# Single additive mask constant and a rebalanced Vector/Scalar schedule in the hypergraph-attention layer

A Trainium2 kernel in raw Bass, reviewed for correctness before it was run.

## The reference

~~~python
import numpy as np
import jax
import jax.numpy as jnp
def _softmax(x, axis=-1):
    return jax.nn.softmax(x, axis=axis)
def _gelu(x):
    return jax.nn.gelu(x, approximate=True)
def _silu(x):
    return jax.nn.silu(x)
def _sigmoid(x):
    return jax.nn.sigmoid(x)
def _layernorm(x, axis=-1, eps=1e-05):
    m = jnp.mean(x, axis=axis, keepdims=True)
    v = jnp.var(x, axis=axis, keepdims=True)
    return (x - m) / jnp.sqrt(v + eps)
def _scatter_add(tgt, idx, src, axis=0):
    return tgt.at[idx].add(src)
def _segment_sum(src, seg, n):
    return jax.ops.segment_sum(src, seg, n)
kernel_name = 'mk_adj_resnorm_d2_adj_r2_51872e'
def setup_inputs(seed: int=0):
    np.random.seed(seed)
    _w = jnp.asarray
    def _rec_inputs():
        import jax
        import jax.numpy as jnp
        _gk = jax.random.key(seed)
        x = -0.000929 + 1 * jax.random.normal(jax.random.fold_in(_gk, 1), (8, 1024, 64), jnp.float32)
        _a = jax.random.bernoulli(jax.random.fold_in(_gk, 2), 0.00195312, (1024, 1024))
        _a = jnp.logical_or(_a, jnp.swapaxes(_a, -1, -2))
        _a = jnp.logical_or(_a, jnp.eye(1024, dtype=bool))
        _af = _a.astype(jnp.float32)
        adj = _af
        return (x, adj)
    x, adj = _rec_inputs()
    def _L0_gnn_setup():
        import jax, jax.numpy as jnp
        import numpy as np
        NEG = -1000000000.0
        key = jax.random.key(seed)
        ks = jax.random.split(key, 14)
        B, N, E, NF, NH = (8, 1024, 64, 64, 64)
        x = jax.random.normal(ks[0], (B, N, NF), dtype=jnp.float32)
        base = jax.nn.one_hot(jax.random.randint(ks[1], (N,), 0, E), E, dtype=jnp.float32)
        extra = (jax.random.uniform(ks[2], (N, E)) < 0.03).astype(jnp.float32)
        H = jnp.clip(base + extra, 0.0, 1.0)
        adj = (jax.random.uniform(ks[3], (N, N)) < 0.01).astype(jnp.float32)
        adj = jnp.clip(adj + jnp.eye(N, dtype=jnp.float32), 0.0, 1.0)
        s_in = 1.0 / np.sqrt(NF)
        s_h = 1.0 / np.sqrt(NH)
        W = jax.random.normal(ks[4], (NF, NH), dtype=jnp.float32) * s_in
        W_ind = jax.random.normal(ks[5], (NF, NH), dtype=jnp.float32) * s_in
        a_node = jax.random.normal(ks[6], (NH,), dtype=jnp.float32) * s_h
        a_gn = jax.random.normal(ks[7], (NH,), dtype=jnp.float32) * s_h
        a_ge = jax.random.normal(ks[8], (NH,), dtype=jnp.float32) * s_h
        fcW = jax.random.normal(ks[9], (NH, 2 * NH), dtype=jnp.float32) * s_h
        fcb = jnp.zeros((2 * NH,), dtype=jnp.float32)
        av = jax.random.normal(ks[10], (2 * NH,), dtype=jnp.float32) / np.sqrt(2 * NH)
        return {'x': x, 'H': H, 'adj': adj, 'nhid': NH, 'W': W, 'W_ind': W_ind, 'a_node': a_node, 'a_gn': a_gn, 'a_ge': a_ge, 'fcW': fcW, 'fcb': fcb, 'av': av}
    _L0_gnn_all = _L0_gnn_setup()
    _L0_gnn_in = {k: v for k, v in _L0_gnn_all.items() if k in ('H', 'W', 'W_ind', 'a_node', 'a_gn', 'a_ge', 'fcW', 'fcb', 'av')}
    del _L0_gnn_all
    def _L1_gnn_setup():
        import jax, jax.numpy as jnp
        import numpy as np
        NEG_INF = -1e+16
        def gat_layer(x, graph, W, b):
            h = x @ W
            s = jnp.einsum('bnd,bmd->bnm', h, h) * graph
            s = jnp.where(s == 0.0, NEG_INF, s)
            a = jax.nn.softmax(s, axis=2)
            return jnp.einsum('bnm,bmd->bnd', a, h) + b
        key = jax.random.key(seed)
        k1, k2, k3, k4, k5, k6 = jax.random.split(key, 6)
        B, N, C_IN, HID, HEADS, C_OUT = (16, 512, 64, 128, 8, 64)
        flow_x = jax.random.normal(k1, (B, N, C_IN), dtype=jnp.float32)
        graph = jax.random.randint(k2, (N, N), 0, 2).astype(jnp.float32)
        Wh = jax.random.normal(k3, (HEADS, C_IN, HID), dtype=jnp.float32)
        bh = jax.random.normal(k4, (HEADS, HID), dtype=jnp.float32)
        W_out = jax.random.normal(k5, (HID * HEADS, C_OUT), dtype=jnp.float32)
        b_out = jax.random.normal(k6, (C_OUT,), dtype=jnp.float32)
        return {'flow_x': flow_x, 'graph': graph, 'Wh': Wh, 'bh': bh, 'W_out': W_out, 'b_out': b_out}
    _L1_gnn_all = _L1_gnn_setup()
    _L1_gnn_in = {k: v for k, v in _L1_gnn_all.items() if k in ('Wh', 'bh', 'W_out', 'b_out')}
    del _L1_gnn_all
    return {'x': x, 'adj': adj, 'L0_gnn_H': _L0_gnn_in['H'], 'L0_gnn_W': _L0_gnn_in['W'], 'L0_gnn_W_ind': _L0_gnn_in['W_ind'], 'L0_gnn_a_node': _L0_gnn_in['a_node'], 'L0_gnn_a_gn': _L0_gnn_in['a_gn'], 'L0_gnn_a_ge': _L0_gnn_in['a_ge'], 'L0_gnn_fcW': _L0_gnn_in['fcW'], 'L0_gnn_fcb': _L0_gnn_in['fcb'], 'L0_gnn_av': _L0_gnn_in['av'], 'L1_gnn_Wh': _L1_gnn_in['Wh'], 'L1_gnn_bh': _L1_gnn_in['bh'], 'L1_gnn_W_out': _L1_gnn_in['W_out'], 'L1_gnn_b_out': _L1_gnn_in['b_out']}
def reference(x, adj, L0_gnn_H, L0_gnn_W, L0_gnn_W_ind, L0_gnn_a_node, L0_gnn_a_gn, L0_gnn_a_ge, L0_gnn_fcW, L0_gnn_fcb, L0_gnn_av, L1_gnn_Wh, L1_gnn_bh, L1_gnn_W_out, L1_gnn_b_out):
    import jax
    import jax.numpy as jnp
    def _L0_gnn_ref(x, H, adj, nhid, W, W_ind, a_node, a_gn, a_ge, fcW, fcb, av):
        import jax, jax.numpy as jnp
        import numpy as np
        NEG = -1000000000.0
        h = x @ W
        maskEN = H.T
        s = jax.nn.leaky_relu(h @ a_node, 0.2)
        logits = jnp.where(maskEN[None, :, :] > 0, s[:, None, :], NEG)
        alpha = jax.nn.softmax(logits, axis=-1)
        agg = jnp.einsum('ben,bnf->bef', alpha, h)
        beta = jax.nn.sigmoid((h @ a_gn)[:, None, :] + (agg @ a_ge)[:, :, None])
        all_he = beta[..., None] * h[:, None, :, :] + (1.0 - beta[..., None]) * agg[:, :, None, :]
        deg = jnp.maximum(adj.sum(-1), 1.0)[:, None]
        industry = jnp.einsum('nm,bmf->bnf', adj / deg, x @ W_ind)
        all_he = jax.nn.elu(all_he)
        he = jax.nn.elu(agg)
        def attn_scores(f):
            return jnp.tanh(f @ fcW + fcb) @ av
        se = attn_scores(he)
        logits2 = jnp.where(H[None, :, :] > 0, se[:, None, :], NEG)
        coefs1 = jax.nn.softmax(logits2, axis=-1)
        g = jnp.einsum('bne,benf->bnf', coefs1, all_he)
        pair = jnp.stack([industry, g], axis=2)
        coefs2 = jax.nn.softmax(attn_scores(pair), axis=-1)
        out = jnp.einsum('bnk,bnkf->bnf', coefs2, pair)
        return out
    def _L1_gnn_ref(flow_x, graph, Wh, bh, W_out, b_out):
        import jax, jax.numpy as jnp
        import numpy as np
        NEG_INF = -1e+16
        def gat_layer(x, graph, W, b):
            h = x @ W
            s = jnp.einsum('bnd,bmd->bnm', h, h) * graph
            s = jnp.where(s == 0.0, NEG_INF, s)
            a = jax.nn.softmax(s, axis=2)
            return jnp.einsum('bnm,bmd->bnd', a, h) + b
        heads = jax.vmap(lambda W, b: gat_layer(flow_x, graph, W, b))(Wh, bh)
        H, B, N, D = heads.shape
        cat = jnp.moveaxis(heads, 0, 2).reshape(B, N, H * D)
        x = jax.nn.leaky_relu(cat, negative_slope=0.01)
        out = gat_layer(x, graph, W_out, b_out)
        return jax.nn.leaky_relu(out, negative_slope=0.01)
    x = _layernorm(x + _L0_gnn_ref(x, L0_gnn_H, adj, 64, L0_gnn_W, L0_gnn_W_ind, L0_gnn_a_node, L0_gnn_a_gn, L0_gnn_a_ge, L0_gnn_fcW, L0_gnn_fcb, L0_gnn_av), axis=-1)
    x = _layernorm(x + _L1_gnn_ref(x, adj, L1_gnn_Wh, L1_gnn_bh, L1_gnn_W_out, L1_gnn_b_out), axis=-1)
    return x
_drawn_inputs = setup_inputs
def setup_inputs(seed=0):
    import zlib
    import numpy as np
    out = dict(_drawn_inputs(seed))
    spreads = {'L0_gnn_fcb': (0.0, 0.8)}
    factors = {'L0_gnn_a_ge': 3.797, 'L1_gnn_b_out': 7.49}
    for name, (base, spread) in spreads.items():
        noise = np.random.default_rng([zlib.crc32(name.encode()), seed]).standard_normal(out[name].shape)
        drawn = base * np.exp(spread * noise) if base else spread * noise
        out[name] = jnp.asarray(drawn.astype(out[name].dtype))
    for name, factor in factors.items():
        out[name] = (out[name] * factor).astype(out[name].dtype)
    return out
~~~

## The kernel before

This version passed the check below.

Parts that the change does not touch are left out, as marked.

~~~python
from contextlib import ExitStack
import concourse.bass as bass
from concourse import mybir
ALU = mybir.AluOpType
ACT = mybir.ActivationFunctionType
AX = mybir.AxisListType
F32 = mybir.dt.float32
F16 = mybir.dt.float16
BF16 = mybir.dt.bfloat16
P = 128
B, N, F = 8, 1024, 64
E = 64
NT = N // P
HEADS, HID = 8, 128
HALF = 512
K2 = E // 2
OFF_EDGE = 1.0e9
OFF_GRAPH = -float(2 ** 53)
EPS = 1e-5
BIG = 3.0e38
class Net:
    pass
def setup(nc, g, s):
    with ExitStack() as ctx:
        def sb(name, shape, dt=F32):
            return ctx.enter_context(nc.sbuf_tensor(name, shape, dt))
        def sem(name):
            return ctx.enter_context(nc.semaphore(name))
        ps = ctx.enter_context(nc.psum_tensor("ps_setup", [P, 8, HALF], F32))
# ... lines 30 to 49 left out
        WEIGHTS = 15
        with nc.Block() as block:
            @block.sync
            def _(sp):
# ... lines 54 to 70 left out
                for t in range(NT):
                    sp.dma_start(adj[:, t, :], g.adj[t * P:(t + 1) * P, :]).then_inc(loaded_adj[t], 16)
            @block.gpsimd
            def _(pool):
                nc.gpsimd.memset(s.ident[:, :], 0.0).then_inc(zeroed, 1)
                pool.wait_ge(zeroed, 1)
                nc.gpsimd.affine_select(out=s.ident[:, :], in_=s.ident[:, :], compare_op=ALU.not_equal, fill=1.0,
# ... lines 78 to 81 left out
                nc.gpsimd.tensor_tensor(x_lo[:, :, :, :], s.X[:, :, :].rearrange("p (b t) f -> p t b f", b=B), x_hi[:, :, :, :],
                                        ALU.subtract).then_inc(x_lo_ready, 1)
            @block.vector
            def _(dve):
                dve.wait_ge(ident_ready, 1)
                nc.vector.tensor_copy(s.ident16[:, :], s.ident[:, :]).then_inc(stacked, 1)
                nc.vector.tensor_tensor(s.twice[:, :], s.ident[:, 0:F], s.ident[:, F:P], ALU.add).then_inc(stacked, 1)
                dve.wait_ge(stacked, 2)
                nc.vector.tensor_copy(
                    s.pick[:, :, :, :],
                    s.twice[:, :].rearrange("p (j k) -> p k j", j=2).unsqueeze(3).broadcast_to([P, K2, 2, F])).then_inc(stacked, 1)
                dve.wait_ge(loaded_x, 16)
                nc.vector.tensor_copy(x_hi[:, :, :, :], s.X[:, :, :].rearrange("p (b t) f -> p t b f", b=B)).then_inc(x_hi_ready, 1)
                dve.wait_ge(loaded_w, 16 * WEIGHTS)
                nc.vector.tensor_copy(s.w_hi[:, :, :], wh[:, :, :]).then_inc(wa_ready, 1)
                dve.wait_ge(wa_ready, 1)
                nc.vector.tensor_tensor(s.w_lo[:, :, :], wh[:, :, :], s.w_hi[:, :, :], ALU.subtract).then_inc(stacked, 1)
                nc.vector.tensor_copy(s.wout_hi[:, :, :], wout[:, :, :]).then_inc(wout_ready, 1)
                dve.wait_ge(wout_ready, 1)
                nc.vector.tensor_tensor(s.wout_lo[:, :, :], wout[:, :, :], s.wout_hi[:, :, :], ALU.subtract).then_inc(stacked, 1)
                nc.vector.tensor_copy(s.anode[:, :], cols[:, 0:1].broadcast_to([F, E])).then_inc(stacked, 1)
                nc.vector.tensor_copy(s.agn[:, :], cols[:, 1:2].broadcast_to([F, P])).then_inc(stacked, 1)
                nc.vector.tensor_copy(s.age[:, :], cols[:, 2:3]).then_inc(stacked, 1)
                nc.vector.tensor_copy(s.av[:, :], avc[:, 0:1].broadcast_to([P, P])).then_inc(stacked, 1)
                nc.vector.tensor_scalar(s.nav[:, :], avc[:, 0:1].broadcast_to([P, F]), -1.0, None, ALU.mult).then_inc(stacked, 1)
                nc.vector.tensor_scalar(s.mask[:, :, :], hrow[:, :, :], 0.0, None, ALU.is_gt).then_inc(mask_ready, 1)
                dve.wait_ge(mask_ready, 1)
                nc.vector.tensor_scalar(s.off[:, :, :], s.mask[:, :, :], 1.0, OFF_EDGE, ALU.subtract, ALU.mult).then_inc(stacked, 1)
                dve.wait_ge(whT_psum, 1)
                nc.vector.tensor_copy(whT[:, :, :, :],
                                      ps[:, 0, :].rearrange("p (h f) -> p h f", h=HEADS).unsqueeze(2).broadcast_to([P, HEADS, 2, F])
                                      ).then_inc(whT_ready, 1)
                dve.wait_ge(maskT_psum, 1)
                nc.vector.tensor_copy(s.maskT[:, :], ps[0:E, 4:6, :].rearrange("p a n -> p (a n)")).then_inc(maskT_ready, 1)
                dve.wait_ge(maskT_ready, 1)
                nc.vector.tensor_scalar(s.offT[:, :], s.maskT[:, :], 1.0, OFF_EDGE, ALU.subtract, ALU.mult).then_inc(stacked, 1)
                dve.wait_ge(gram_psum, 1)
                gp = ps[:, 1:3, :].rearrange("p a n -> p (a n)")
                nc.vector.tensor_copy(s.gram[:, :], gp).then_inc(gram_hi, 1)
                dve.wait_ge(gram_hi, 1)
                nc.vector.tensor_tensor(s.gram[F:P, :], gp[F:P, :], s.gram[F:P, :], ALU.subtract).then_inc(gram_hi, 1)
                for t in range(NT):
                    dve.wait_ge(loaded_adj[t], 16)
                    nc.vector.tensor_scalar(s.offgraph[:, t, :], adj[:, t, :], 0.0, OFF_GRAPH, ALU.is_equal, ALU.mult).then_inc(stacked, 1)
                dve.wait_ge(deg_psum, 1)
                nc.vector.tensor_scalar(rdeg[:, :], ps[:, 4:6, :].rearrange("p a n -> p (a n)"), 1.0, None, ALU.max).then_inc(deg_floor, 1)
                dve.wait_ge(deg_floor, 1)
                nc.vector.reciprocal(rdeg[:, :], rdeg[:, :]).then_inc(rdeg_ready, 1)
                dve.wait_ge(rdeg_ready, 1)
                for c in range(B // 2):
                    dve.wait_ge(mean_psum, c + 1)
                    a = 2 * (c % 2)
                    nc.vector.tensor_tensor(s.meanT[:, c, :], ps[:, a:a + 2, :].rearrange("p a n -> p (a n)"), rdeg[:, :],
                                            ALU.mult).then_inc(mean_ready, 1)
            @block.scalar
            def _(act):
                for t in range(NT):
                    act.wait_ge(loaded_adj[t], 16)
                    nc.scalar.copy(adj16[:, t, :], adj[:, t, :]).then_inc(adj16_ready, 1)
                for m in range(NT):
                    act.wait_ge(adjT_psum, m + 1)
                    nc.scalar.copy(adjT[:, m, :].bitcast(F32), ps[:, 6 + m % 2, :]).then_inc(adjT_ready, 1)
            @block.tensor
            def _(pe):
                pe.wait_ge(ident_ready, 1)
                pe.wait_ge(loaded_w, 16 * WEIGHTS)
                for h in range(HEADS):
                    last = nc.tensor.transpose(ps[:, 0, h * F:(h + 1) * F], wh[0:F, h, :], s.ident[0:F, 0:F])
                last.then_inc(whT_psum, 1)
                pe.wait_ge(mask_ready, 1)
                for t in range(NT):
                    last = nc.tensor.transpose(ps[0:E, 4 + t // 4, (t % 4) * P:(t % 4 + 1) * P], s.mask[:, t, :], s.ident[:, :])
                last.then_inc(maskT_psum, 1)
                pe.wait_ge(whT_ready, 1)
                for h in range(HEADS):
                    w = whT[:, h, :, :].rearrange("p j f -> p (j f)")
                    last = nc.tensor.matmul(ps[:, 1 + h // 4, (h % 4) * P:(h % 4 + 1) * P], w, w, start=True, stop=True)
                last.then_inc(gram_psum, 1)
                pe.wait_ge(adj16_ready, NT)
                for m in range(NT):
                    if m >= 2:
# ... lines 163 to 167 left out
                def columns(a, lhsT, m, start, stop):
                    for half in range(2):
                        last = nc.tensor.matmul(ps[:, a + half, :], lhsT, adjT[:, m, half * HALF:(half + 1) * HALF], start=start, stop=stop)
                    return last
                pe.wait_ge(maskT_ready, 1)
                pe.wait_ge(adjT_ready, NT)
                pe.wait_ge(zeroed, 3)
# ... lines 175 to 186 left out
def layer0(nc, s):
    with ExitStack() as ctx:
        def sb(name, shape, dt=F32):
            return ctx.enter_context(nc.sbuf_tensor(name, shape, dt))
        def sem(name):
            return ctx.enter_context(nc.semaphore(name))
        ps = ctx.enter_context(nc.psum_tensor("ps_layer0", [P, 8, HALF], F32))
        def banks(a, rows=P):
            return ps[0:rows, a:a + 2, :].rearrange("p a n -> p (a n)")
        GATES, COEFS, SUMS, MISC = 0, 2, 4, 6
        BUFS, BUFS_W = 4, 8
        LAG_W, LAG_MERGE, LAG_SUM = 3, 4, 6
# ... lines 199 to 208 left out
        r64, e64, ur, heT, thf = (sb("l0_relu", [F, E]), sb("l0_exp", [F, E]), sb("l0_u_plus_relu", [F, E]),
                                  sb("l0_heT", [F, E]), sb("l0_tanh", [P, E]))
        l2, cmx, csum, crec = sb("l0_logits", [P, NT, E]), sb("l0_c_max", [P, NT]), sb("l0_c_sum", [P, NT]), sb("l0_c_rec", [P, NT])
        cd, cT, cob = sb("l0_c_twice", [P, NT, 2, E]), sb("l0_cT_twice", [P, N]), sb("l0_c_rest", [E, N])
        cb = z
        mb, gT, iT = sb("l0_mean", [F, N]), sb("l0_gT", [F, N]), sb("l0_indT", [F, N])
        t1, t2, sg = al, h2[:, :, :].rearrange("p t f -> p (t f)"), xT
        gate_ps, gated, relu_rdy, exp_rdy, added, coef_ps, weighted, merged, summed = (
            sem(n) for n in ("gate_ps", "gated", "relu_rdy", "exp_rdy", "added", "coef_ps", "weighted", "merged", "summed"))
        names = ("xb_rdy mean_rdy leaked masked sh_rdy al_exp arec_rdy al_rdy aggc_rdy r_rdy e_rdy ur_rdy he_rdy "
                 "be_rdy bhi_rdy bst_rdy l2b l2m l2c l2_exp l2s l2r cd_rdy chi_rdy cst_rdy cb_rdy cob_rdy "
                 "gT_rdy df_rdy sg_rdy dfs_rdy o_rdy").split()
        S = {n: sem("l0_" + n) for n in names}
        misc_full, misc_free = sem("l0_misc_full"), sem("l0_misc_free")
        PREP = "xT h2T s h2 alT agg q fc se p cT cbB".split()
        TAIL = "ind fi fg d oT".split()
        BOTH = "ind xT h2T s h2 alT fi agg q fc se p fg cT d cbB oT".split()
        class Phase:
            def __init__(self, b, pair, par, base, run=True, prev=True, prep=True, tail=True):
                self.b, self.pair, self.par, self.base, self.run, self.prev, self.prep, self.tail = b, pair, par, base, run, prev, prep, tail
                order = BOTH if prep and tail else PREP if prep else TAIL
# ... lines 230 to 249 left out
        with nc.Block() as block:
            @block.sync
            def _(sp):
                def fetch_x(n):
                    sp.dma_start(xb[:, :, :], s.X[:, bass.ds(n * NT, NT), :]).then_inc(S["xb_rdy"], 16)
                def slot(ph, k):
                    if ph.prep and k == 0:
# ... lines 257 to 259 left out
                    if ph.run and k == 12:
                        if ph.tail:
                            sp.wait_ge(misc_full, ph.use["ind"] + 1)
                        rows = slice(ph.par * F, ph.par * F + F)
                        sp.dma_start(mb[:, :], s.meanT[rows, bass.ds(ph.pair, 1), :].rearrange("p o n -> p (o n)")).then_inc(S["mean_rdy"], 16)
                in_order(sp, slot)
            @block.gpsimd
            def _(pool):
                def slot(ph, k):
                    i = K2 * ph.b + k
                    late = ph.lagging(k, LAG_MERGE)
                    if late and merged_into(late[0]):
                        j, b, _ = late
                        pool.wait_ge(weighted, K2 * b + j + 1)
                        w = rb[:, j % BUFS_W, :]
                        nc.gpsimd.tensor_tensor(w, w, rb[:, (j - 1) % BUFS_W, :], ALU.add).then_inc(merged, 1)
                    if ph.run:
                        pool.wait_ge(exp_rdy, i + 1)
                        r = rb[:, k % BUFS_W, :]
                        nc.gpsimd.tensor_tensor(r, r, vb[:, k % BUFS, :], ALU.add).then_inc(added, 1)
                in_order(pool, slot)
            @block.scalar
            def _(act):
                def slot(ph, k):
                    b, use, i = ph.b, ph.use, K2 * ph.b + k
                    if ph.run:
                        v, r = vb[:, k % BUFS, :], rb[:, k % BUFS_W, :]
                        act.wait_ge(gated, i + 1)
                        if ph.reused(k, BUFS_W):
                            act.wait_ge(summed, i - BUFS_W + 1)
                        nc.scalar.activation(r, v, ACT.Relu, bias=nagg[:, ph.par, k:k + 1], scale=-1.0).then_inc(relu_rdy, 1)
                        act.wait_ge(relu_rdy, i + 1)
                        nc.scalar.activation(v, r, ACT.Exp, scale=-1.0).then_inc(exp_rdy, 1)
                    def full(name):
                        act.wait_ge(misc_full, use[name] + 1)
                    if ph.tail:
                        if k == 0:
                            full("ind")
                            nc.scalar.copy(iT[:, :], banks(MISC, F)).then_inc(misc_free, 1)
                        if k == 12:
                            full("fi")
# ... lines 301 to 304 left out
                        if k == 26:
                            full("d")
                            nc.scalar.activation(sg[:, :], banks(MISC, F), ACT.Tanh, scale=0.5).then_inc(misc_free, 1)
                    if ph.prep:
                        if k == 2:
                            full("xT")
                            nc.scalar.copy(xT[:, :], banks(MISC, F)).then_inc(misc_free, 1)
                        if k == 4:
                            full("h2T")
                            nc.scalar.copy(h2T[:, 1 - ph.par, :], banks(MISC)).then_inc(misc_free, 1)
                        if k == 6:
                            full("s")
                            nc.scalar.copy(z[:, :], banks(MISC, E)).then_inc(misc_free, 1)
                        if k == 8:
                            full("h2")
                            nc.scalar.copy(h2[:, :, :].rearrange("p t f -> p (t f)"), banks(MISC)).then_inc(misc_free, 1)
                            act.wait_ge(S["sh_rdy"], b + 2)
                            nc.scalar.activation(al[0:E, :], al[0:E, :], ACT.Exp, bias=nmx[:, 0:1], scale=-1.0,
                                                 accum_out=asum[:, 0:1]).then_inc(S["al_exp"], 1)
                        if k == 14:
                            act.wait_ge(misc_free, use["agg"] + 1)
                            nc.scalar.activation(r64[:, :], aggT[:, 0, :], ACT.Relu, scale=-1.0).then_inc(S["r_rdy"], 1)
                            act.wait_ge(S["r_rdy"], b + 2)
                            nc.scalar.activation(e64[:, :], r64[:, :], ACT.Exp, scale=-1.0).then_inc(S["e_rdy"], 1)
                        if k == 16:
                            full("fc")
                            nc.scalar.activation(thf[:, :], ps[:, MISC, 0:E], ACT.Tanh, bias=s.fcb[:, 0:1]).then_inc(misc_free, 1)
                        if k == 20:
                            full("p")
                            nc.scalar.activation(beta[:, :], banks(MISC), ACT.Tanh, bias=qh[:, 0:1], scale=0.5).then_inc(misc_free, 1)
                            act.wait_ge(S["l2c"], b + 2)
                            nc.scalar.activation(l2[:, :, :], l2[:, :, :], ACT.Exp).then_inc(S["l2_exp"], 1)
                        if k == 24:
                            full("cT")
                            nc.scalar.copy(cT[:, :], banks(MISC)).then_inc(misc_free, 1)
                in_order(act, slot)
            @block.vector
            def _(dve):
                def slot(ph, k):
                    b, use, i = ph.b, ph.use, K2 * ph.b + k
                    if ph.run:
                        dve.wait_ge(gate_ps, i + 1)
                        if ph.reused(k, BUFS):
                            dve.wait_ge(added, i - BUFS + 1)
                        nc.vector.scalar_tensor_tensor(out=vb[:, k % BUFS, :], in0=h2T[:, ph.par, :], scalar=aggc[:, ph.par, k:k + 1],
                                                       in1=banks(GATES), op0=ALU.subtract, op1=ALU.mult).then_inc(gated, 1)
                    late = ph.lagging(k, LAG_W)
                    if late:
# ... lines 353 to 356 left out
                    if ph.prev and k == LAG_SUM - 1:
                        dve.wait_ge(summed, K2 * b)
                        nc.vector.scalar_tensor_tensor(out=gT[:, :], in0=banks(SUMS, F), scalar=-1.0, in1=glin[:, 1 - ph.par, :],
                                                       op0=ALU.add, op1=ALU.add).then_inc(S["gT_rdy"], 1)
                    if ph.tail:
                        finish(ph, k)
                    if ph.prep:
                        prepare(ph, k)
                def finish(ph, k):
                    b, use = ph.b, ph.use
                    if k == 28:
                        dve.wait_ge(misc_free, use["d"] + 1)
                        nc.vector.tensor_tensor(iT[:, :], iT[:, :], gT[:, :], ALU.subtract).then_inc(S["df_rdy"], 1)
                        nc.vector.tensor_scalar(sg[:, :], sg[:, :], 0.5, 0.5, ALU.mult, ALU.add).then_inc(S["sg_rdy"], 1)
                    if k == 29:
                        dve.wait_ge(S["df_rdy"], b)
                        dve.wait_ge(S["sg_rdy"], b)
                        nc.vector.tensor_tensor(sg[:, :], sg[:, :], iT[:, :], ALU.mult).then_inc(S["dfs_rdy"], 1)
                        dve.wait_ge(S["dfs_rdy"], b)
                        nc.vector.tensor_tensor(sg[:, :], sg[:, :], gT[:, :], ALU.add).then_inc(S["o_rdy"], 1)
                    if k == 31:
                        dve.wait_ge(misc_full, use["oT"] + 1)
                        rows = s.X[:, bass.ds((b - 1) * NT, NT), :]
                        nc.vector.tensor_tensor(rows, ps[:, MISC, :].rearrange("p (t f) -> p t f", t=NT), rows, ALU.add).then_inc(misc_free, 1)
                def prepare(ph, k):
                    b, use, nxt = ph.b, ph.use, 1 - ph.par
                    def step(name):
                        dve.wait_ge(S[name], b + 2)
                    def full(name):
                        dve.wait_ge(misc_full, use[name] + 1)
                    if k == 7:
                        dve.wait_ge(misc_free, use["s"] + 1)
                        nc.vector.scalar_tensor_tensor(out=al[0:E, :], in0=z[:, :], scalar=0.2, in1=z[:, :], op0=ALU.mult,
                                                       op1=ALU.max).then_inc(S["leaked"], 1)
                        step("leaked")
                        nc.vector.tensor_tensor(z[:, :], al[0:E, :], s.maskT[:, :], ALU.mult).then_inc(S["masked"], 1)
                    if k == 8:
                        step("masked")
                        dve.nop(nofuse=True)
                        nc.vector.tensor_tensor_reduce(al[0:E, :], z[:, :], s.offT[:, :], -1.0, BIG, ALU.add, ALU.min,
                                                       nmx[:, 0:1]).then_inc(S["sh_rdy"], 1)
                    if k == 10:
                        step("al_exp")
                        nc.vector.reciprocal(arec[:, :], asum[:, :]).then_inc(S["arec_rdy"], 1)
                        step("arec_rdy")
                        nc.vector.tensor_scalar(al[0:E, :], al[0:E, :], arec[:, 0:1], None, ALU.mult).then_inc(S["al_rdy"], 1)
                    if k == 11:
                        full("alT")
                        nc.vector.tensor_copy(alT[:, :, :].rearrange("p t e -> p (t e)"), ps[:, MISC, :]).then_inc(misc_free, 1)
                    if k == 13:
                        full("agg")
                        nc.vector.tensor_copy(agg[:, :], ps[0:E, MISC, 0:F])
                        nc.vector.tensor_copy(aggc[0:F, nxt, :], ps[0:F, MISC + 1, 0:K2])
                        nc.vector.tensor_copy(aggc[F:P, nxt, :], ps[F:P, MISC + 1, K2:E]).then_inc(S["aggc_rdy"], 1)
                        nc.vector.tensor_copy(aggT[:, :, :], ps[0:F, MISC + 1, 0:E].unsqueeze(1).broadcast_to([F, 2, E])).then_inc(misc_free, 1)
                        step("aggc_rdy")
                        nc.vector.tensor_scalar(nagg[:, nxt, :], aggc[:, nxt, :], -1.0, None, ALU.mult)
                    if k == 15:
                        full("q")
                        nc.vector.tensor_scalar(qh[:, :], ps[:, MISC, 0:1], 0.5, None, ALU.mult).then_inc(misc_free, 1)
                        step("e_rdy")
                        nc.vector.tensor_tensor(ur[:, :], aggT[:, 0, :], r64[:, :], ALU.add).then_inc(S["ur_rdy"], 1)
                        step("ur_rdy")
                        nc.vector.scalar_tensor_tensor(out=heT[:, :], in0=e64[:, :], scalar=-1.0, in1=ur[:, :], op0=ALU.add,
                                                       op1=ALU.add).then_inc(S["he_rdy"], 1)
                    if k == 18:
                        full("se")
                        nc.vector.tensor_tensor(l2[:, :, :], ps[:, MISC, 0:E].unsqueeze(1).broadcast_to([P, NT, E]), s.mask[:, :, :],
                                                ALU.mult).then_inc(misc_free, 1)
                        dve.wait_ge(misc_free, use["se"] + 1)
                        nc.vector.tensor_tensor(l2[:, :, :], l2[:, :, :], s.off[:, :, :], ALU.add).then_inc(S["l2b"], 1)
                    if k == 19:
                        step("l2b")
                        nc.vector.tensor_reduce(cmx[:, :], l2[:, :, :], AX.X, ALU.max).then_inc(S["l2m"], 1)
                        step("l2m")
                        nc.vector.tensor_tensor(l2[:, :, :], l2[:, :, :], cmx[:, :].unsqueeze(2).broadcast_to([P, NT, E]),
                                                ALU.subtract).then_inc(S["l2c"], 1)
                    if k == 21:
                        dve.wait_ge(misc_free, use["p"] + 1)
                        nc.vector.tensor_scalar(beta[:, :], beta[:, :], 0.5, 0.5, ALU.mult, ALU.add).then_inc(S["be_rdy"], 1)
                        step("be_rdy")
                        nc.vector.tensor_copy(bst[:, nxt, :], beta[:, :]).then_inc(S["bhi_rdy"], 1)
                    if k == 22:
                        step("l2_exp")
                        nc.vector.tensor_reduce(csum[:, :], l2[:, :, :], AX.X, ALU.add).then_inc(S["l2s"], 1)
                        step("l2s")
                        nc.vector.reciprocal(crec[:, :], csum[:, :]).then_inc(S["l2r"], 1)
                        step("l2r")
                        nc.vector.tensor_tensor(cd[:, :, 0, :], l2[:, :, :], crec[:, :].unsqueeze(2).broadcast_to([P, NT, E]), ALU.mult)
                    if k == 23:
                        nc.vector.tensor_tensor(cd[:, :, 1, :], l2[:, :, :], crec[:, :].unsqueeze(2).broadcast_to([P, NT, E]),
                                                ALU.mult).then_inc(S["cd_rdy"], 1)
                    if k == 24:
                        step("bhi_rdy")
                        nc.vector.tensor_tensor(bst[F:P, nxt, :], beta[F:P, :], bst[F:P, nxt, :], ALU.subtract).then_inc(S["bst_rdy"], 1)
                    if k == 25:
                        dve.wait_ge(misc_free, use["cT"] + 1)
                        nc.vector.tensor_tensor(cb[:, :], cT[0:E, :], beta[0:E, :], ALU.mult).then_inc(S["cb_rdy"], 1)
                        nc.vector.tensor_copy(cst[:, nxt, :], cT[:, :]).then_inc(S["chi_rdy"], 1)
                    if k == 26:
                        step("cb_rdy")
                        nc.vector.tensor_tensor(cob[:, :], cT[0:E, :], cb[:, :], ALU.subtract).then_inc(S["cob_rdy"], 1)
                    if k == 27:
                        step("chi_rdy")
                        nc.vector.tensor_tensor(cst[F:P, nxt, :], cT[F:P, :], cst[F:P, nxt, :], ALU.subtract).then_inc(S["cst_rdy"], 1)
                    if k == 30:
                        full("cbB")
                        nc.vector.tensor_tensor(glin[:, nxt, :], banks(MISC, F), h2T[0:F, nxt, :], ALU.mult).then_inc(misc_free, 1)
                in_order(dve, slot)
            @block.tensor
            def _(pe):
# ... lines 468 to 474 left out
                def slot(ph, k):
                    b, i = ph.b, K2 * ph.b + k
                    if ph.run:
                        if k == 0:
                            pe.wait_ge(S["bst_rdy"], b + 1)
                        if not (isinstance(i, int) and i == 0):
                            pe.wait_ge(gated, i)
                        wide(GATES, pick(k), bst[:, ph.par, :]).then_inc(gate_ps, 1)
                    late = ph.lagging(k, LAG_W)
                    if late:
                        j, b_late, par = late
                        if j == 0:
                            pe.wait_ge(S["cst_rdy"], b + 1)
                        if j > 0 or ph.prev:
                            pe.wait_ge(weighted, K2 * b_late + j)
                        wide(COEFS, pick(j), cst[:, par, :]).then_inc(coef_ps, 1)
                    late = ph.lagging(k, LAG_SUM)
                    if late:
                        j, b_late, _ = late
                        if j == 0:
                            pe.wait_ge(S["cob_rdy"], b + 1)
                            if ph.prev:
                                pe.wait_ge(S["gT_rdy"], b)
                            pe.nop(nofuse=True)
                            wide(SUMS, agg[:, :], cob[:, :], stop=False, rows=F)
# ... lines 500 to 519 left out
                def finish(ph, k):
                    b = ph.b
                    if k == 0:
                        pe.wait_ge(S["mean_rdy"], 16 * b)
                        freed(ph, "ind")
                        wide(MISC, s.wind[:, :], mb[:, :], rows=F).then_inc(misc_full, 1)
                    if k == 12:
                        freed(ph, "fi")
                        wide(MISC, s.fcw[:, :], iT[:, :]).then_inc(misc_full, 1)
                    if k == 22:
                        pe.wait_ge(S["gT_rdy"], b)
                        freed(ph, "fg")
                        wide(MISC, s.fcw[:, :], gT[:, :]).then_inc(misc_full, 1)
                    if k == 26:
                        freed(ph, "d")
# ... lines 535 to 539 left out
                    if k == 30:
                        pe.wait_ge(S["o_rdy"], b)
                        freed(ph, "oT")
                        for t in range(NT):
                            last = nc.tensor.transpose(ps[:, MISC, t * F:(t + 1) * F], sg[:, t * P:(t + 1) * P], s.ident[0:F, 0:F])
                        last.then_inc(misc_full, 1)
                def prepare(ph, k):
                    b, nxt = ph.b, 1 - ph.par
                    def step(name):
                        pe.wait_ge(S[name], b + 2)
                    if k == 2:
                        pe.wait_ge(S["xb_rdy"], 16 * (b + 2))
                        freed(ph, "xT")
                        transposed(xb)
# ... lines 554 to 556 left out
                    if k == 6:
                        freed(ph, "s")
                        wide(MISC, s.anode[:, :], h2T[0:F, nxt, :], rows=E).then_inc(misc_full, 1)
                    if k == 8:
                        freed(ph, "h2")
# ... lines 562 to 589 left out
                    if k == 20:
                        freed(ph, "p")
                        wide(MISC, s.agn[:, :], h2T[0:F, nxt, :]).then_inc(misc_full, 1)
                    if k == 24:
                        step("cd_rdy")
# ... lines 595 to 604 left out
def norm(nc, s, name):
    with ExitStack() as ctx:
        def sb(n, shape, dt=F32):
            return ctx.enter_context(nc.sbuf_tensor(f"{name}_{n}", shape, dt))
        def sem(n):
            return ctx.enter_context(nc.semaphore(f"{name}_{n}"))
        T = B * NT
# ... lines 612 to 616 left out
        with nc.Block() as block:
            @block.vector
            def _(dve):
                nc.vector.tensor_reduce(mean[:, :], s.X[:, :, :], AX.X, ALU.add).then_inc(summed, 1)
                dve.wait_ge(summed, 1)
                nc.vector.tensor_scalar(mean[:, :], mean[:, :], 1.0 / F, None, ALU.mult).then_inc(meaned, 1)
# ... lines 623 to 638 left out
def layer1(nc, s, out):
    with ExitStack() as ctx:
        def sb(name, shape, dt=F32):
            return ctx.enter_context(nc.sbuf_tensor(name, shape, dt))
        def pb(name, shape, dt=F32):
            return ctx.enter_context(nc.psum_tensor(name, shape, dt))
        def sem(name):
            return ctx.enter_context(nc.semaphore(name))
# ... lines 647 to 684 left out
        USE_END = use_switch(B - 1) + 3
# ... lines 686 to 706 left out
        with nc.Block() as block:
# ... lines 708 to 1022 left out
            def _(dve):
# ... lines 1024 to 1102 left out
                def scale(b):
                    rows = s.X[:, b * NT:(b + 1) * NT, :]
                    nc.vector.tensor_tensor(rows, rows, var_all[:, b * NT:(b + 1) * NT].unsqueeze(2).broadcast_to([P, NT, F]),
                                            ALU.mult).then_inc(normed, 1)
                def body(q, src, nxt, extra):
                    for t in range(NT):
                        keep(q, t)
# ... lines 1110 to 1114 left out
                class Steps:
# ... lines 1116 to 1121 left out
                    def head_0(self, b, q, after_out):
# ... lines 1123 to 1132 left out
                        body(q, head[0], True, extra)
                    def head_h(self, b, q, h, par):
                        use = use_head(b, h)
                        def extra(t):
# ... lines 1137 to 1191 left out
            def _(pool):
                def lo(q, t):
# ... lines 1194 to 1196 left out
                    pool.wait_ge(hi_done, i + 1)
                    nc.gpsimd.tensor_tensor(pl[:, t % 4, :], pbuf[:, t % 4, :], ph[:, t % 4, :], ALU.subtract).then_inc(lo_done, 1)
                def split_z(n, q):
                    pool.wait_ge(z_ready, q + 1)
                    pool.nop(nofuse=True)
                    nc.gpsimd.tensor_scalar(zs[:, :, 0, :], zf[:, :, :], 1.0, 0.0, ALU.mult, ALU.add).then_inc(z_hi, 1)
                    pool.wait_ge(z_hi, n + 1)
                    nc.gpsimd.tensor_tensor(zs[:, :, 1, :], zf[:, :, :], zs[:, :, 0, :], ALU.subtract).then_inc(z_split, 1)
                def split_cat(n, h, half):
                    pool.wait_ge(cat_ready, 2 * n + half + 1)
                    nc.gpsimd.tensor_tensor(cat_part(1, h, half), catf[:, half, :], cat_part(0, h, half), ALU.subtract).then_inc(cat_split, 1)
                def body(q, nxt, extra):
                    for t in range(NT):
                        if t + 2 < NT:
# ... lines 1211 to 1214 left out
                class Steps:
# ... lines 1216 to 1219 left out
                    def head_0(self, b, q, after_out):
# ... lines 1221 to 1223 left out
                        body(q, True, extra)
                    def head_h(self, b, q, h, par):
                        def extra(t):
                            if t == 1:
# ... lines 1228 to 1256 left out
def build(nc, g, out):
    with ExitStack() as ctx:
        def sb(name, shape, dt=F32):
            return ctx.enter_context(nc.sbuf_tensor(name, shape, dt))
        s = Net()
        s.X = sb("x_all", [P, B * NT, F])
        s.meanT, s.wind = sb("neighbours_meanT", [P, B // 2, N]), sb("w_ind", [F, F])
        s.offgraph = sb("off_graph", [P, NT, N], BF16)
        s.ident, s.ident16, s.ones = sb("ident", [P, P]), sb("ident16", [P, P], F16), sb("ones", [P, F])
        s.twice, s.pick = sb("twice", [P, F]), sb("pick_edge", [P, K2, 2, F], F16)
        s.w2, s.fcw, s.fcb = sb("w_twice", [F, P]), sb("fcw", [F, P]), sb("fcb", [P, 1])
        s.anode, s.agn, s.age = sb("a_node", [F, E]), sb("a_gn", [F, P]), sb("a_ge", [F, 1])
        s.av, s.nav = sb("av", [P, P]), sb("minus_av", [P, F])
        s.mask, s.off = sb("mask", [P, NT, E]), sb("off_edge", [P, NT, E])
        s.maskT, s.offT = sb("maskT", [E, N]), sb("off_edgeT", [E, N])
        s.w_hi, s.w_lo = sb("w_hi", [P, HEADS, HID], F16), sb("w_lo", [P, HEADS, HID], F16)
        s.gram = sb("gram", [P, HEADS * P], F16)
        s.wout_hi, s.wout_lo = sb("wout_hi", [P, HEADS, F], F16), sb("wout_lo", [P, HEADS, F], F16)
        s.bh, s.bout = sb("bh", [P, HEADS]), sb("bout", [P, F])
        setup(nc, g, s)
        layer0(nc, s)
        norm(nc, s, "norm0")
        layer1(nc, s, out)
_INS = {"x": "x", "adj": "adj", "L0_gnn_H": "H", "L0_gnn_W": "W", "L0_gnn_W_ind": "W_ind", "L0_gnn_a_node": "a_node",
        "L0_gnn_a_gn": "a_gn", "L0_gnn_a_ge": "a_ge", "L0_gnn_fcW": "fcW", "L0_gnn_fcb": "fcb", "L0_gnn_av": "av",
        "L1_gnn_Wh": "Wh", "L1_gnn_bh": "bh", "L1_gnn_W_out": "W_out", "L1_gnn_b_out": "b_out"}
def kernel(**inputs):
# ... lines 1284 to 1289 left out
    for name, short in _INS.items():
        a = _np.ascontiguousarray(inputs[name])
        arrays[f"in_{name}"] = a
        g.__dict__[short] = nc.dram_tensor(f"in_{name}", a.shape, _mybir.dt.from_np(a.dtype), kind="ExternalInput").ap()
    out = nc.dram_tensor("out", (B, N, F), F32, kind="ExternalOutput").ap()
# ... lines 1295 to 1298 left out
~~~

## The change

The change drops the 0/1 masks and builds the edge offsets directly as `-2**53` or zero. One add then masks a logit, because fp32 absorbs any small score into the constant. It moves three elementwise passes (the alpha scaling and the copies into `bst` and `cst`) from the Vector engine to the Scalar engine. It also subtracts `gT` from `iT` earlier in the phase and folds the sigmoid's half-and-shift into two fused instructions, so the Vector engine issues fewer instructions per phase.

~~~diff
--- before.py
+++ after.py
@@ -13,10 +13,9 @@
 NT = N // P
 HEADS, HID = 8, 128
 HALF = 512
 K2 = E // 2
-OFF_EDGE = 1.0e9
-OFF_GRAPH = -float(2 ** 53)
+OFF = float(2 ** 53)
 EPS = 1e-5
 BIG = 3.0e38
 class Net:
     pass
@@ -103,27 +102,23 @@
                 nc.vector.tensor_copy(s.agn[:, :], cols[:, 1:2].broadcast_to([F, P])).then_inc(stacked, 1)
                 nc.vector.tensor_copy(s.age[:, :], cols[:, 2:3]).then_inc(stacked, 1)
                 nc.vector.tensor_copy(s.av[:, :], avc[:, 0:1].broadcast_to([P, P])).then_inc(stacked, 1)
                 nc.vector.tensor_scalar(s.nav[:, :], avc[:, 0:1].broadcast_to([P, F]), -1.0, None, ALU.mult).then_inc(stacked, 1)
-                nc.vector.tensor_scalar(s.mask[:, :, :], hrow[:, :, :], 0.0, None, ALU.is_gt).then_inc(mask_ready, 1)
-                dve.wait_ge(mask_ready, 1)
-                nc.vector.tensor_scalar(s.off[:, :, :], s.mask[:, :, :], 1.0, OFF_EDGE, ALU.subtract, ALU.mult).then_inc(stacked, 1)
+                nc.vector.tensor_scalar(s.off[:, :, :], hrow[:, :, :], 0.0, -OFF, ALU.is_le, ALU.mult).then_inc(mask_ready, 1)
                 dve.wait_ge(whT_psum, 1)
                 nc.vector.tensor_copy(whT[:, :, :, :],
                                       ps[:, 0, :].rearrange("p (h f) -> p h f", h=HEADS).unsqueeze(2).broadcast_to([P, HEADS, 2, F])
                                       ).then_inc(whT_ready, 1)
                 dve.wait_ge(maskT_psum, 1)
-                nc.vector.tensor_copy(s.maskT[:, :], ps[0:E, 4:6, :].rearrange("p a n -> p (a n)")).then_inc(maskT_ready, 1)
-                dve.wait_ge(maskT_ready, 1)
-                nc.vector.tensor_scalar(s.offT[:, :], s.maskT[:, :], 1.0, OFF_EDGE, ALU.subtract, ALU.mult).then_inc(stacked, 1)
+                nc.vector.tensor_copy(s.offT[:, :], ps[0:E, 4:6, :].rearrange("p a n -> p (a n)")).then_inc(maskT_ready, 1)
                 dve.wait_ge(gram_psum, 1)
                 gp = ps[:, 1:3, :].rearrange("p a n -> p (a n)")
                 nc.vector.tensor_copy(s.gram[:, :], gp).then_inc(gram_hi, 1)
                 dve.wait_ge(gram_hi, 1)
                 nc.vector.tensor_tensor(s.gram[F:P, :], gp[F:P, :], s.gram[F:P, :], ALU.subtract).then_inc(gram_hi, 1)
                 for t in range(NT):
                     dve.wait_ge(loaded_adj[t], 16)
-                    nc.vector.tensor_scalar(s.offgraph[:, t, :], adj[:, t, :], 0.0, OFF_GRAPH, ALU.is_equal, ALU.mult).then_inc(stacked, 1)
+                    nc.vector.tensor_scalar(s.offgraph[:, t, :], adj[:, t, :], 0.0, -OFF, ALU.is_equal, ALU.mult).then_inc(stacked, 1)
                 dve.wait_ge(deg_psum, 1)
                 nc.vector.tensor_scalar(rdeg[:, :], ps[:, 4:6, :].rearrange("p a n -> p (a n)"), 1.0, None, ALU.max).then_inc(deg_floor, 1)
                 dve.wait_ge(deg_floor, 1)
                 nc.vector.reciprocal(rdeg[:, :], rdeg[:, :]).then_inc(rdeg_ready, 1)
@@ -149,9 +144,9 @@
                     last = nc.tensor.transpose(ps[:, 0, h * F:(h + 1) * F], wh[0:F, h, :], s.ident[0:F, 0:F])
                 last.then_inc(whT_psum, 1)
                 pe.wait_ge(mask_ready, 1)
                 for t in range(NT):
-                    last = nc.tensor.transpose(ps[0:E, 4 + t // 4, (t % 4) * P:(t % 4 + 1) * P], s.mask[:, t, :], s.ident[:, :])
+                    last = nc.tensor.transpose(ps[0:E, 4 + t // 4, (t % 4) * P:(t % 4 + 1) * P], s.off[:, t, :], s.ident[:, :])
                 last.then_inc(maskT_psum, 1)
                 pe.wait_ge(whT_ready, 1)
                 for h in range(HEADS):
                     w = whT[:, h, :, :].rearrange("p j f -> p (j f)")
@@ -214,11 +209,11 @@
         mb, gT, iT = sb("l0_mean", [F, N]), sb("l0_gT", [F, N]), sb("l0_indT", [F, N])
         t1, t2, sg = al, h2[:, :, :].rearrange("p t f -> p (t f)"), xT
         gate_ps, gated, relu_rdy, exp_rdy, added, coef_ps, weighted, merged, summed = (
             sem(n) for n in ("gate_ps", "gated", "relu_rdy", "exp_rdy", "added", "coef_ps", "weighted", "merged", "summed"))
-        names = ("xb_rdy mean_rdy leaked masked sh_rdy al_exp arec_rdy al_rdy aggc_rdy r_rdy e_rdy ur_rdy he_rdy "
-                 "be_rdy bhi_rdy bst_rdy l2b l2m l2c l2_exp l2s l2r cd_rdy chi_rdy cst_rdy cb_rdy cob_rdy "
-                 "gT_rdy df_rdy sg_rdy dfs_rdy o_rdy").split()
+        names = ("xb_rdy mean_rdy leaked sh_rdy al_exp arec_rdy al_rdy aggc_rdy r_rdy e_rdy ur_rdy he_rdy "
+                 "be_rdy bhi_rdy bst_rdy l2m l2c l2_exp l2s l2r cd_rdy chi_rdy cst_rdy cb_rdy cob_rdy "
+                 "gT_rdy df_rdy dfs_rdy o_rdy").split()
         S = {n: sem("l0_" + n) for n in names}
         misc_full, misc_free = sem("l0_misc_full"), sem("l0_misc_free")
         PREP = "xT h2T s h2 alT agg q fc se p cT cbB".split()
         TAIL = "ind fi fg d oT".split()
@@ -320,8 +315,11 @@
                             nc.scalar.copy(h2[:, :, :].rearrange("p t f -> p (t f)"), banks(MISC)).then_inc(misc_free, 1)
                             act.wait_ge(S["sh_rdy"], b + 2)
                             nc.scalar.activation(al[0:E, :], al[0:E, :], ACT.Exp, bias=nmx[:, 0:1], scale=-1.0,
                                                  accum_out=asum[:, 0:1]).then_inc(S["al_exp"], 1)
+                        if k == 9:
+                            act.wait_ge(S["arec_rdy"], b + 2)
+                            nc.scalar.activation(al[0:E, :], al[0:E, :], ACT.Copy, scale=arec[:, 0:1]).then_inc(S["al_rdy"], 1)
                         if k == 14:
                             act.wait_ge(misc_free, use["agg"] + 1)
                             nc.scalar.activation(r64[:, :], aggT[:, 0, :], ACT.Relu, scale=-1.0).then_inc(S["r_rdy"], 1)
                             act.wait_ge(S["r_rdy"], b + 2)
@@ -333,11 +331,17 @@
                             full("p")
                             nc.scalar.activation(beta[:, :], banks(MISC), ACT.Tanh, bias=qh[:, 0:1], scale=0.5).then_inc(misc_free, 1)
                             act.wait_ge(S["l2c"], b + 2)
                             nc.scalar.activation(l2[:, :, :], l2[:, :, :], ACT.Exp).then_inc(S["l2_exp"], 1)
+                        if k == 21:
+                            act.wait_ge(S["be_rdy"], b + 2)
+                            nc.scalar.copy(bst[:, 1 - ph.par, :], beta[:, :]).then_inc(S["bhi_rdy"], 1)
                         if k == 24:
                             full("cT")
                             nc.scalar.copy(cT[:, :], banks(MISC)).then_inc(misc_free, 1)
+                        if k == 25:
+                            act.wait_ge(misc_free, use["cT"] + 1)
+                            nc.scalar.copy(cst[:, 1 - ph.par, :], cT[:, :]).then_inc(S["chi_rdy"], 1)
                 in_order(act, slot)
             @block.vector
             def _(dve):
                 def slot(ph, k):
@@ -363,18 +367,20 @@
                     if ph.prep:
                         prepare(ph, k)
                 def finish(ph, k):
                     b, use = ph.b, ph.use
+                    if k == 14:
+                        dve.wait_ge(misc_full, use["fi"] + 1)
+                        nc.vector.tensor_tensor(iT[:, :], iT[:, :], gT[:, :], ALU.subtract).then_inc(S["df_rdy"], 1)
                     if k == 28:
                         dve.wait_ge(misc_free, use["d"] + 1)
-                        nc.vector.tensor_tensor(iT[:, :], iT[:, :], gT[:, :], ALU.subtract).then_inc(S["df_rdy"], 1)
-                        nc.vector.tensor_scalar(sg[:, :], sg[:, :], 0.5, 0.5, ALU.mult, ALU.add).then_inc(S["sg_rdy"], 1)
+                        dve.wait_ge(S["df_rdy"], b)
+                        nc.vector.scalar_tensor_tensor(out=sg[:, :], in0=sg[:, :], scalar=1.0, in1=iT[:, :], op0=ALU.add,
+                                                       op1=ALU.mult).then_inc(S["dfs_rdy"], 1)
                     if k == 29:
-                        dve.wait_ge(S["df_rdy"], b)
-                        dve.wait_ge(S["sg_rdy"], b)
-                        nc.vector.tensor_tensor(sg[:, :], sg[:, :], iT[:, :], ALU.mult).then_inc(S["dfs_rdy"], 1)
                         dve.wait_ge(S["dfs_rdy"], b)
-                        nc.vector.tensor_tensor(sg[:, :], sg[:, :], gT[:, :], ALU.add).then_inc(S["o_rdy"], 1)
+                        nc.vector.scalar_tensor_tensor(out=sg[:, :], in0=sg[:, :], scalar=0.5, in1=gT[:, :], op0=ALU.mult,
+                                                       op1=ALU.add).then_inc(S["o_rdy"], 1)
                     if k == 31:
                         dve.wait_ge(misc_full, use["oT"] + 1)
                         rows = s.X[:, bass.ds((b - 1) * NT, NT), :]
                         nc.vector.tensor_tensor(rows, ps[:, MISC, :].rearrange("p (t f) -> p t f", t=NT), rows, ALU.add).then_inc(misc_free, 1)
@@ -385,22 +391,18 @@
                     def full(name):
                         dve.wait_ge(misc_full, use[name] + 1)
                     if k == 7:
                         dve.wait_ge(misc_free, use["s"] + 1)
-                        nc.vector.scalar_tensor_tensor(out=al[0:E, :], in0=z[:, :], scalar=0.2, in1=z[:, :], op0=ALU.mult,
+                        nc.vector.scalar_tensor_tensor(out=z[:, :], in0=z[:, :], scalar=0.2, in1=z[:, :], op0=ALU.mult,
                                                        op1=ALU.max).then_inc(S["leaked"], 1)
+                    if k == 8:
                         step("leaked")
-                        nc.vector.tensor_tensor(z[:, :], al[0:E, :], s.maskT[:, :], ALU.mult).then_inc(S["masked"], 1)
-                    if k == 8:
-                        step("masked")
                         dve.nop(nofuse=True)
                         nc.vector.tensor_tensor_reduce(al[0:E, :], z[:, :], s.offT[:, :], -1.0, BIG, ALU.add, ALU.min,
                                                        nmx[:, 0:1]).then_inc(S["sh_rdy"], 1)
-                    if k == 10:
+                    if k == 9:
                         step("al_exp")
                         nc.vector.reciprocal(arec[:, :], asum[:, :]).then_inc(S["arec_rdy"], 1)
-                        step("arec_rdy")
-                        nc.vector.tensor_scalar(al[0:E, :], al[0:E, :], arec[:, 0:1], None, ALU.mult).then_inc(S["al_rdy"], 1)
                     if k == 11:
                         full("alT")
                         nc.vector.tensor_copy(alT[:, :, :].rearrange("p t e -> p (t e)"), ps[:, MISC, :]).then_inc(misc_free, 1)
                     if k == 13:
@@ -420,23 +422,19 @@
                         nc.vector.scalar_tensor_tensor(out=heT[:, :], in0=e64[:, :], scalar=-1.0, in1=ur[:, :], op0=ALU.add,
                                                        op1=ALU.add).then_inc(S["he_rdy"], 1)
                     if k == 18:
                         full("se")
-                        nc.vector.tensor_tensor(l2[:, :, :], ps[:, MISC, 0:E].unsqueeze(1).broadcast_to([P, NT, E]), s.mask[:, :, :],
-                                                ALU.mult).then_inc(misc_free, 1)
+                        nc.vector.tensor_tensor(l2[:, :, :], ps[:, MISC, 0:E].unsqueeze(1).broadcast_to([P, NT, E]), s.off[:, :, :],
+                                                ALU.add).then_inc(misc_free, 1)
                         dve.wait_ge(misc_free, use["se"] + 1)
-                        nc.vector.tensor_tensor(l2[:, :, :], l2[:, :, :], s.off[:, :, :], ALU.add).then_inc(S["l2b"], 1)
+                        nc.vector.tensor_reduce(cmx[:, :], l2[:, :, :], AX.X, ALU.max).then_inc(S["l2m"], 1)
                     if k == 19:
-                        step("l2b")
-                        nc.vector.tensor_reduce(cmx[:, :], l2[:, :, :], AX.X, ALU.max).then_inc(S["l2m"], 1)
                         step("l2m")
                         nc.vector.tensor_tensor(l2[:, :, :], l2[:, :, :], cmx[:, :].unsqueeze(2).broadcast_to([P, NT, E]),
                                                 ALU.subtract).then_inc(S["l2c"], 1)
                     if k == 21:
                         dve.wait_ge(misc_free, use["p"] + 1)
                         nc.vector.tensor_scalar(beta[:, :], beta[:, :], 0.5, 0.5, ALU.mult, ALU.add).then_inc(S["be_rdy"], 1)
-                        step("be_rdy")
-                        nc.vector.tensor_copy(bst[:, nxt, :], beta[:, :]).then_inc(S["bhi_rdy"], 1)
                     if k == 22:
                         step("l2_exp")
                         nc.vector.tensor_reduce(csum[:, :], l2[:, :, :], AX.X, ALU.add).then_inc(S["l2s"], 1)
                         step("l2s")
@@ -451,9 +449,8 @@
                         nc.vector.tensor_tensor(bst[F:P, nxt, :], beta[F:P, :], bst[F:P, nxt, :], ALU.subtract).then_inc(S["bst_rdy"], 1)
                     if k == 25:
                         dve.wait_ge(misc_free, use["cT"] + 1)
                         nc.vector.tensor_tensor(cb[:, :], cT[0:E, :], beta[0:E, :], ALU.mult).then_inc(S["cb_rdy"], 1)
-                        nc.vector.tensor_copy(cst[:, nxt, :], cT[:, :]).then_inc(S["chi_rdy"], 1)
                     if k == 26:
                         step("cb_rdy")
                         nc.vector.tensor_tensor(cob[:, :], cT[0:E, :], cb[:, :], ALU.subtract).then_inc(S["cob_rdy"], 1)
                     if k == 27:
@@ -1266,10 +1263,9 @@
         s.twice, s.pick = sb("twice", [P, F]), sb("pick_edge", [P, K2, 2, F], F16)
         s.w2, s.fcw, s.fcb = sb("w_twice", [F, P]), sb("fcw", [F, P]), sb("fcb", [P, 1])
         s.anode, s.agn, s.age = sb("a_node", [F, E]), sb("a_gn", [F, P]), sb("a_ge", [F, 1])
         s.av, s.nav = sb("av", [P, P]), sb("minus_av", [P, F])
-        s.mask, s.off = sb("mask", [P, NT, E]), sb("off_edge", [P, NT, E])
-        s.maskT, s.offT = sb("maskT", [E, N]), sb("off_edgeT", [E, N])
+        s.off, s.offT = sb("off_edge", [P, NT, E]), sb("off_edgeT", [E, N])
         s.w_hi, s.w_lo = sb("w_hi", [P, HEADS, HID], F16), sb("w_lo", [P, HEADS, HID], F16)
         s.gram = sb("gram", [P, HEADS * P], F16)
         s.wout_hi, s.wout_lo = sb("wout_hi", [P, HEADS, F], F16), sb("wout_lo", [P, HEADS, F], F16)
         s.bh, s.bout = sb("bh", [P, HEADS]), sb("bout", [P, F])
~~~

## The check

The check is the build for the chip, then a run in the instruction-level simulator with its race detector on. The run must end, and the outputs must be finite and agree with the reference within bounds. The ways it can end:

A. it passes
B. a data race: two accesses to the same memory (SBUF, PSUM or DRAM) that nothing orders, a PSUM bank conflict among them
C. a semaphore race: a wait that different increments can meet, or an increment or clear that is not ordered with a wait and can change what the wait sees
D. deadlock or hang: instructions wait on each other for ever, whether the build finds the cycle, the simulator stops, or the run times out
E. NaN or inf turns up in an output or on the way
F. wrong values: finite, but they differ from the reference by more than the check allows
G. a read of memory that was never written or still holds another tile's data, or an access out of bounds
H. the build refuses the kernel: no space, an operand or instruction that the hardware rules do not allow, or a check of the builder such as low-precision accumulation
I. the chip stops the program with an error

## The review, before the run

**Masks.** `hrow <= 0` times `-OFF` gives -2^53 or -0. One fp32 ulp at 2^53 is 2^30, so `se + off` is exactly -2^53 where masked and `se` elsewhere. Every node has its base edge, and each of the 64 edges gets about 16 base members plus 30 extra ones, so no row is wholly masked. The exponent of -2^53 is 0, as it was for -1e9. A power of two survives the PE transpose exactly. Safe.

**Setup semaphores.** `mask_ready` now counts the write of `s.off`, and PE waits for 1 before transposing it. `maskT_ready` counts the copy out of banks 4–5, and PE still waits on it before reusing those banks. `stacked` loses two increments, but its only visible wait is `wait_ge(stacked, 2)`, near the start. Safe.

**Alpha on ACT.** The chain is `sh_rdy`, Exp/`al_exp`, reciprocal/`arec_rdy`, ACT scale/`al_rdy`. ACT's read of its own Exp result is covered through DVE. ACT slot 9 waits on DVE slot 9, which waits on ACT no later than slot 8, so there is no cycle. `al` is reused as `t1` only after `full("fi")`, which follows the alT transposes on PE.

**`bst` and `cst` on ACT.** The `bst` copy waits `be_rdy`. DVE's later subtraction waits `bhi_rdy`, which also covers DVE's own write of `beta`. The `cst` copy waits `misc_free` at `use["cT"] + 1`, which covers ACT's own write of `cT`. Earlier PE reads of the same parity are ordered through `coef_ps`/`gate_ps`, DVE, then `gated`. Safe.

**`z` and `l2`.** The leaky step is an elementwise in-place op, and slot 8 waits `leaked`. The max reduction waits on the add's `misc_free`, and slot 19 waits `l2m`. Safe.

**Gate algebra.** `(tanh + 1) * (i - g)`, then `0.5 * that + g`, equals the old formula. `df_rdy` and `dfs_rdy` rise once per tail phase, matching the waits for `b`.

**The early `iT -= gT`.** This deserves the least trust. It moved from slot 28 to slot 14 and waits only on `misc_full` for `fi`. That wait covers PE's read of `iT` and, through `freed(ph, "fi")`, ACT's write of `iT`. The instruction also reads `gT`, which DVE itself wrote at slot `LAG_SUM - 1` = 5 with `.then_inc(S["gT_rdy"], 1)`.

At slot 28 the old wait on `misc_free` for `d` reached back through PE's slot-22 `pe.wait_ge(S["gT_rdy"], b)`. Slot 14 comes before that.

In phases b = 1..7 another path exists. At slot 6, lagging j = 0 makes PE run `if ph.prev: pe.wait_ge(S["gT_rdy"], b)`, and `fi` follows on PE at slot 12. So `misc_full` for `fi` implies that `gT` is finished.

The drain phase, b = 8, has a tail and a previous phase but no run. Its lagging work can only be the leftover of batch 7: j = 26..31 in slots 0..5. There cannot be a j = 0 at slot 6, since that would wait `cob_rdy` for 9 when only 8 preparations occur. PE therefore reaches `fi` at slot 12 without a wait on `gT_rdy`, and `fi` itself waits only on `freed`, which is ACT's copy of `ind`.

DVE's side of the drain has no `gated` work, and its lagging weights end at slot 2. The `gT` write at slot 5 and the `gT` read at slot 14 are then consecutive DVE instructions. The only wait between them is on a count that does not depend on the write.

The Trainium skill's VectorE page says that the pipeline drain does not make a same-engine read-after-write safe without a semaphore. Every other such pair visible here has a wait, for example `step("leaked")` or `wait_ge(S["dfs_rdy"], b)`. A race detector should report `gT` in the last phase. A `dve.wait_ge(S["gT_rdy"], b)` at slot 14 would close it. The remaining doubt is the hidden `Phase.lagging` code and how strictly the detector treats one engine.

**Build.** Removed names have no visible remaining use. ACT Copy with a per-partition scale is an ordinary operand form. SBUF use falls.

Chances: A 0.22, B 0.66, C 0.03, D 0.03, E 0.01, F 0.02, G 0.01, H 0.02, I 0.00.

Forecast: B.

## The result

The version failed with a data race.

~~~text
RaceCondition: Single-core race (core 0)
READ(l0_gT) without proper synchronization with prior op WRITE(l0_gT) which is DVE instruction #788, but this READ is only synchronized with DVE instructions through #787.
Prior Instruction I-3215 : DVE TensorScalarPtr wait:S[summed]>=256 out=[dt.float32@l0_gT_set:[[1024, 64], [1, 1024]]] in=[dt.float32@ps_layer0_set+2048:[[4096, 64], [1, 1024]], -1, dt.float32@l0_linear_set+1024:[[2048, 64], [1, 1024]]] op0=AluOpType.add reverse0=False op1=AluOpType.add reverse1=False apply_transpose=False is_tensor_scalar_addr=False is_scalar_tensor_tensor=True is_tensor_tensor_scan=False negate_second_output=False  update:S[l0_gT_rdy]++1
Current Instruction I-3217 : DVE TensorTensor wait:S[l0_misc_full]>=133 out=[dt.float32@l0_indT_set:[[1024, 64], [1, 1024]]] in=[dt.float32@l0_indT_set:[[1024, 64], [1, 1024]], dt.float32@l0_gT_set:[[1024, 64], [1, 1024]]] op=AluOpType.subtract  update:S[l0_df_rdy]++1
~~~

## The repair

A later version passed the same check. Against the failing version:

~~~diff
--- before.py
+++ after.py
@@ -363,18 +363,19 @@
                         nc.vector.scalar_tensor_tensor(out=gT[:, :], in0=banks(SUMS, F), scalar=-1.0, in1=glin[:, 1 - ph.par, :],
                                                        op0=ALU.add, op1=ALU.add).then_inc(S["gT_rdy"], 1)
                     if ph.tail:
                         finish(ph, k)
                     if ph.prep:
                         prepare(ph, k)
                 def finish(ph, k):
                     b, use = ph.b, ph.use
                     if k == 14:
+                        dve.wait_ge(S["gT_rdy"], b)
                         dve.wait_ge(misc_full, use["fi"] + 1)
                         nc.vector.tensor_tensor(iT[:, :], iT[:, :], gT[:, :], ALU.subtract).then_inc(S["df_rdy"], 1)
                     if k == 28:
                         dve.wait_ge(misc_free, use["d"] + 1)
                         dve.wait_ge(S["df_rdy"], b)
                         nc.vector.scalar_tensor_tensor(out=sg[:, :], in0=sg[:, :], scalar=1.0, in1=iT[:, :], op0=ALU.add,
                                                        op1=ALU.mult).then_inc(S["dfs_rdy"], 1)
                     if k == 29:
                         dve.wait_ge(S["dfs_rdy"], b)
~~~

## Why

**The fault.** The change moves `nc.vector.tensor_tensor(iT[:, :], iT[:, :], gT[:, :], ALU.subtract)` from slot 28 of `finish` to slot 14. It replaces the wait `dve.wait_ge(misc_free, use["d"] + 1)` with `dve.wait_ge(misc_full, use["fi"] + 1)`. The operand `gT` is written by DVE itself at `k == LAG_SUM - 1`, which is slot 5, with `.then_inc(S["gT_rdy"], 1)`. Nothing in the new slot 14 waits for that increment.

**What ordered it before.** At slot 22 PE runs `pe.wait_ge(S["gT_rdy"], b)` before the `fg` matmul. The `d` step comes later on PE, and ACT's Tanh frees it. DVE's wait on `misc_free` for `d` therefore implied that `gT` had landed. The `fi` step is at slot 12, ahead of slot 22, so `misc_full` for `fi` does not carry that fact by this route.

**Why the last phase.** In a phase that runs a batch after an earlier one, PE starts lagging j = 0 at slot 6 and executes `if ph.prev: pe.wait_ge(S["gT_rdy"], b)`. That comes before `fi`, so `fi` happens to imply `gT`. The drain phase has no j = 0, and PE reaches `fi` without that wait.

The message points to the drain. The write waits `S[summed]>=256`, and the code waits `K2 * b`, so 32·b = 256 and b = 8. The read waits `S[l0_misc_full]>=133`. Suppose the preparation phase and batch 0 use PREP (12 steps each), batches 1 to 6 use BOTH (17 each), and batch 7 uses TAIL (5). The total is 24 + 102 + 5 = 131. In the drain `ind` makes 132 and `fi` makes 133, which is the printed number.

The write is DVE instruction #788, and the read is synchronized only through #787. The waits reach back to the DVE instruction just before the write, and not to the write itself. DVE issues both in program order, but the checker does not take that as completion.

**The repair.** Its one added line is `dve.wait_ge(S["gT_rdy"], b)` at slot 14. `gT_rdy` rises once in each phase with `ph.prev` set, so the count reaches b only with phase b's own write. The wait is a true completion edge on the producer, so it cures the fault and does not merely quiet the report. It adds no cycle, because the write precedes it on DVE and waits only on `summed`. The existing wait on `misc_full` is still needed for PE's read of `iT` and ACT's write of it.

The constant `OFF`, the masks, the three passes moved to ACT and the fused gate instructions stayed as they were in the version that passed. They have no part in the fault.

**Not settled.** `Phase.lagging` and the phase list are left out, so the phase counts above are a reconstruction that matches 133. The run stopped at this report. It does not itself show which instruction #787 is.

## On a chip

Harm is possible, though no chip run is shown. The Trainium skill's VectorE page reports that a DVE instruction can read the tail of the preceding instruction's output stale when no semaphore stands between them, and here the code issues the two back to back on DVE in the drain phase, with only the `misc_full` wait, which does not depend on the write, between them. The case measured there read the tail at once, while this subtract starts at column 0 of 1024, so it does not show that this pair would read stale data. Any stale columns would enter `iT - gT` for the last batch, and the time the `fi` matmul takes could also hide the fault.

## The review in hindsight

The review forecast B and named the pair, the phase and the repair line. The deciding step was to ask what the new wait implies, and to ask it separately for each kind of phase. It found that "`misc_full` for `fi` implies that `gT` is finished" holds for b = 1..7 through PE's slot-6 wait, then saw that the drain phase has no j = 0 and loses that path.

Checking only a steady-state phase would have closed the suspicion wrongly. The tool's `S[summed]>=256` confirms b = 8. The doubt it kept, over the unseen `Phase.lagging` and the strictness of the detector on one engine, was fair, and the run resolved it for this pair.

## What to carry to other kernels

When an instruction moves earlier and its wait is swapped for an earlier one, list each operand again and find which wait now covers its last write, including writes by the same engine. Check the first and last phases of a software pipeline separately, because an ordering that passes through another engine's work disappears where that work is absent. Prefer a direct wait on the producer's own semaphore to one that holds only through a chain.
